# Cross-attention followed by causal self-attention with gated expert projections

A Trainium2 kernel in raw Bass, and a series of changes to it. Each change is traced through the code, then its result is given.

The kernel walks eight batches of four 128-row tiles, with eight slots per tile, one for each pair of experts; the first two and last two batches are unrolled and four run in a hardware loop. The tensor engine fills the PSUM banks `psT`, `psM`, `psO` and `psQ`, the scalar and vector engines split results into high and low parts that three products combine, Pool makes the powers and mask limits, and SP moves most of the data. `H` holds by turns a raw tile for the moments and the normalised rows that are transposed, and `X2` holds the residual rows of the tile being prepared. Each expert pair is projected into one of four `psQ` banks and added into `acc` under the gate weights in `RW`. Counting semaphores such as `moved`, `expert_added`, `h_ready` and `x2_in` order the engines.

## The inputs

The reference program's inputs, by name, type and shape:

~~~text
x: float32 [8, 512, 512]
ctx_1024: float32 [8, 77, 512]
mask_BxSxS2_bk1: bool [8, 512, 77]
L0_xattn_W_merge: float32 [512, 512]
L0_xattn_b_merge: float32 [512]
L0_ffn_sim_matrix: float32 [512, 16]
L0_ffn_gates: float32 [16]
L0_ffn_q_proj: float32 [16, 512, 64]
L0_ffn_k_proj: float32 [16, 512, 64]
L0_ffn_v_proj: float32 [16, 512, 64]
L0_ffn_o_proj: float32 [16, 64, 512]
~~~

## The kernel

This version passes the check below. Parts that the changes do not touch are left out, as marked.

~~~python
from contextlib import ExitStack
import concourse.bass as bass
from concourse import mybir
ALU = mybir.AluOpType
ACT = mybir.ActivationFunctionType
AX = mybir.AxisListType
F32 = mybir.dt.float32
F32R = mybir.dt.float32r
U8 = mybir.dt.uint8
U32 = mybir.dt.uint32
P = 128
NEG_INF = -1.0e9
CAUSAL_FILL = -1.0e30
LN_EPS = 1e-5
NORM_FLOOR = 1e-12
HEAD_SCALE = 0.125
LEAD = 17
LATE_QK = 2
QK_T_AT = ({15: 0, 18: 1, 31: 2, 34: 3},
           {15: 0, 18: 1, 26: 2, 32: 3})
SCORES_AT = ({18: 0, 20: 1, 34: 2, 36: 3},
             {18: 0, 20: 1, 28: 2, 33: 3})
INVERT_AT = ({19: 0, 21: 1, 35: 2, 37: 3},
            {19: 0, 21: 1, 29: 2, 34: 3})
PROBS_T_AT = ({21: 0, 23: 1, 37: 2, 39: 3},
              {21: 0, 23: 1, 30: 2, 34: 3})
SCALE_AT = ({20: 0, 22: 1, 36: 2, 38: 3}, {20: 0, 22: 1, 30: 2, 34: 3})
GATES_T_AT = {11: 0, 29: 1}
SPREAD_SLOT = 16
SPREAD_1_SLOT = 3
LAST_SPREAD_AT = {31: (0, 1), 34: (2,), 36: (3,)}
VALUES_AT = ({25: 0, 41: 1}, {25: 0, 35: 1})
MIX_AT = ({26: (0, 0), 27: (0, 1), 28: (0, 2), 29: (0, 3),
# ... lines 34 to 36 left out
MIX_LO_AT = tuple({k + 1: job for k, job in at.items()} for at in MIX_AT)
PROJECT_AT = ({k + 2: job + ((0, 1),) for k, job in MIX_AT[0].items()},
# ... lines 39 to 41 left out
STORE_Y_AT = ({31: 0, 33: 1, 47: 2, 48: 3}, {38: 0, 39: 1, 47: 2, 48: 3})
Y_AT = ({31: 0, 32: 1, 47: 2, 48: 3},
        {38: 0, 39: 1, 41: 2, 42: 3})
GATES_1_SLOT, GATES_3_SLOT = 0, 1
ADD_AT = {0: (), 1: (0, 1), 2: (2,), 3: (3,), 4: (4,), 5: (5,), 6: (6,), 7: (7,)}
SUM_SLOT, NORM_SLOT, H_T_SLOT = 2, 4, 6
X1_HIGH_SLOT, X1_MOMENTS_SLOT, X1_SCORE_SLOT, X1_INV_SLOT, X1_LOW_SLOT = 2, 3, 4, 5, 6
SLICE_SLOT = 6
G_AT = {17: 0, 19: 1, 21: 2, 23: 3}
G_OUT_AT = 24
CENTRE_AT, CTX_T_AT = 21, {22: (0,), 23: (2,)}
X1_LEAD = 5
WHOLE = 6
SCORE_4_SLOT, ATT_4_SLOT = 3, 4
WO_AT = {9 + 2 * n: n for n in range(8)}
WO_LOAD_AT = {5: 0, 11: 1}
RESID_SLOT = 25
class Seq:
    def __init__(self):
        self.base, self.k, self.static = 0, 0, 0
    def step(self):
        self.k += 1
        return self.base + self.k
    def now(self):
        return self.base + self.k
    def bank(self):
        return (self.static + self.k - 1) % 2
    def enter(self, turn, per):
        assert per % 2 == 0
        self.first = self.base + self.k
        self.base, self.static, self.k = self.first + per * turn, self.first, 0
    def leave(self, per, turns):
        assert self.k == per, (self.k, per)
        self.base = self.static = self.first + per * turns
        self.k = 0
def products(a, b):
    return ((a[0], b[0]), (a[0], b[1]), (a[1], b[0]))
def cross_attention_then_experts_kernel(nc, x, x_t, ctx_in, mask, merge_t, bias, sim, gates, w_qkv, w_o, out):
    B, S, D = x.shape
    C = ctx_in.shape[1]
    E = sim.shape[1]
    DH = w_qkv.shape[2] // E // 3
    TILES = S // P
    KC = D // P
    Q3 = 3 * DH
    PW = 2 * Q3
    PAIRS = E // 2
    SLOTS = TILES * PAIRS
    OC = E * DH // P
    CP = C + 1
    N_TILES = B * TILES
    W_COLS = w_qkv.shape[1] * w_qkv.shape[2]
    assert TILES == 4 and KC == 4 and PAIRS == 8 and DH == 64 and SLOTS == 32 and B == 8 and CP % 2 == 0
    x2_dram = nc.dram_tensor("x2_scratch", (B, S, D), F32, kind="Internal").ap()
    gates_dram = nc.dram_tensor("gates_scratch", (B, 2, E, 2 * P), F32, kind="Internal").ap()
    merge_dram = nc.dram_tensor("merge_scratch", (TILES, 2, P, D), F32, kind="Internal").ap()
    whole = ExitStack()
    with whole:
        def sb(name, shape, dt=F32):
            return whole.enter_context(nc.sbuf_tensor(name, shape, dt))
        def ps(name):
            return whole.enter_context(nc.psum_tensor(name, [P, 512], F32))
        def sem(name):
            return whole.enter_context(nc.semaphore(name))
        def pair(name, shape):
            return (sb(name + "_hi", shape, F32R), sb(name + "_lo", shape, F32R))
        W_CHUNK = E + W_COLS // KC
        with ExitStack() as under:
            def raw(name, shape):
                return under.enter_context(nc.sbuf_tensor(name, shape, F32))
# ... lines 112 to 117 left out
            XT = [raw(f"XT{p}", [P, D]) for p in range(2)]
# ... lines 119 to 122 left out
        V = pair("V", [P, TILES, 2, DH])
# ... lines 124 to 130 left out
        G = (sb("G_hi", [CP, D], F32R), G_lo_over)
# ... lines 132 to 140 left out
        MASK = sb("MASK", [P, X1_LEAD, C], U8)
# ... lines 142 to 155 left out
        H = sb("H", [P, D])
# ... lines 157 to 168 left out
        RW = sb("RW", [P, TILES, E])
# ... lines 170 to 231 left out
        ctx_raw_in, ctx_dumped, centred = sem("ctx_raw_in"), sem("ctx_dumped"), sem("centred")
        merge_in, G_part, G_hi, G_lo = sem("merge_in"), sem("G_part"), sem("G_hi"), sem("G_lo")
        cs_in, cs_hi, cs_lo = sem("cs_in"), sem("cs_hi"), sem("cs_lo")
        x2_in, st_x2 = sem("x2_in"), sem("st_x2")
        res_in = [sem(f"res_in{p}") for p in range(2)]
        y_out = [sem(f"y_out{p}") for p in range(2)]
        stats_ready = sem("stats_ready")
        pow_done, norm_done = sem("pow_done"), sem("norm_done")
        h_ready = sem("h_ready")
        moved, moved_hi, moved_lo = sem("moved"), sem("moved_hi"), sem("moved_lo")
        qkv_summed, expert_added = sem("qkv_summed"), sem("expert_added")
        nat_ready = sem("nat_ready")
        v_hi, v_lo = sem("v_hi"), sem("v_lo")
# ... lines 245 to 247 left out
        mix_hi, mix_lo, mix_used = sem("mix_hi"), sem("mix_lo"), sem("mix_used")
        st_gates = sem("st_gates")
        spread_in, last_in = sem("spread_in"), [sem(f"last_in{u}") for u in range(4)]
        mix_made = sem("mix_made")
        even_projected, y_ready = sem("even_projected"), sem("y_ready")
        gate_in_ready, gate_exp_ready, rw_ready = sem("gate_in_ready"), sem("gate_exp_ready"), sem("rw_ready")
        own_done = sem("own_done")
        MOVES, HIS, OWN_STEPS = 24, 14, 4 * (3 + 5) + 4
        LOOP = B - 4
        PLACED = 32
        def bodies(eng, body, seqs):
            body(0, True, False)
            body(1, True, True)
            with eng.Fori(0, LOOP) as n:
                for s, per in seqs:
                    s.enter(n, per)
                body(n + 2, True, True)
                for s, per in seqs:
                    s.leave(per, LOOP)
            body(B - 2, True, True)
            body(B - 1, True, True)
            body(B, False, True)
        def is_first(b):
            return isinstance(b, int) and b == 0
        def live(n, limit_n):
            return not isinstance(n, int) or n < limit_n
        def first_tile(b, j):
            return is_first(b) and j == 0
        def is_whole(t1):
            return isinstance(t1, int) and t1 < WHOLE
        def job_lists(k, b, qkv, lead):
            j, g = divmod(k, PAIRS)
            prepare = qkv and live(TILES * b + j + 1, N_TILES)
            cross = qkv and live(TILES * b + j + X1_LEAD, N_TILES)
            own = k >= LEAD
            return j, g, prepare, cross, (qkv if own else lead), (b if own else b - 1)
        def first_col(g):
            return E if g == 0 else 0
        def last_batch(ab):
            return isinstance(ab, int) and ab == B - 1
# ... lines 288 to 291 left out
        def tile_copies(k, b, qkv, lead):
            late = k <= LATE_QK
            if not (lead if late else qkv):
                return None
            return QK_T_AT[last_batch(b - 1 if late else b)].get(SLOTS + k if late else k)
# ... lines 297 to 307 left out
        def score_bank(i, ab):
            return psQ[0] if i == 3 and last_batch(ab) else psM
# ... lines 310 to 328 left out
        with nc.Block() as block:
            @block.sync
            def _(sp):
# ... lines 332 to 346 left out
                def load_slice(b, j):
                    rows = ctx_in[bass.ds(b, 1), :, j * P:(j + 1) * P].rearrange("a c d -> c (a d)")
                    sp.dma_start(cs_raw[0:C, :], rows).then_inc(cs_in, 16)
                def keep_x2(t):
                    sp.wait_ge(stats_ready, t + 1)
                    sp.dma_start(row(x2_dram, t), X2[:]).then_inc(st_x2, 16)
                def load_x2(t):
# ... lines 354 to 418 left out
                def body(b, qkv, lead):
                    for k in range(SLOTS):
                        j, g, prepare, cross, attn, ab = job_lists(k, b, qkv, lead)
                        t = TILES * b + j
                        if cross and g == 0 and not (is_first(b) and j == 0):
                            load_xt(t, (j + 1) % 2)
                        for work in bank_jobs(k, b, qkv, lead):
                            n = moves.step()
                            if work == "gates":
                                gates_moved = n
                            if work == "h" and cross and live(t + X1_LEAD + 1, N_TILES):
                                load_x1(t + X1_LEAD + 1, (j + 2) % TILES, n)
                        if qkv and k in G_AT:
                            n = TILES * b + G_AT[k] + 1
                            if live(n, N_TILES - TILES):
                                load_merge(n, (G_AT[k] + 1) % TILES)
                        if prepare and g == SUM_SLOT + 1:
                            keep_x2(t + 1)
                            if live(t + 2, N_TILES):
                                load_slice(b + (j + 2) // TILES, (j + 2) % TILES)
                            if j == 2 and live(b + 2, B):
                                sp.dma_start(ctx_raw[0:C, :], ctx_in[bass.ds(b + 2, 1)].rearrange(
                                    "b c d -> (b c) d")).then_inc(ctx_raw_in, 16)
                        if prepare and g == NORM_SLOT + 1 and live(t + 2, N_TILES):
                            load_x2(t + 2)
                        if is_first(b) and qkv and k in WO_LOAD_AT:
                            h = WO_LOAD_AT[k]
                            sp.dma_start(Wo_raw[:, h * OC // 2:(h + 1) * OC // 2, :],
                                         w_o[:, h * OC // 2:(h + 1) * OC // 2, :]).then_inc(ld_wo[h], 16)
                        if is_first(b) and qkv and k == 9:
                            sp.wait_ge(st_merge, 32 * TILES)
                            load_merge(0, 0)
                        if qkv and k - 1 in GATES_T_AT:
                            store_gates(b, GATES_T_AT[k - 1], gates_moved)
                        if lead and qkv and k == SPREAD_1_SLOT:
                            load_spread(b - 1, 1)
                        if attn and last_batch(ab):
                            for u in LAST_SPREAD_AT.get(k if qkv else SLOTS + k, ()):
                                load_last_spread(u)
                        if attn and job(STORE_Y_AT, k, b) is not None:
                            store_y(ab, job(STORE_Y_AT, k, b))
                        if lead and k == (5 if qkv else 8):
                            load_resid(b - 1, 2)
                            load_resid(b - 1, 3)
                        if qkv and k == RESID_SLOT:
                            load_resid(b, 0)
                            load_resid(b, 1)
# ... lines 466 to 469 left out
            def _(pool):
                pool.memset(ones_f, 1.0).then_inc(pool_init, 1)
                pool.wait_ge(pool_init, 1)
                pool.affine_select(out=ident[:], in_=ones_f, compare_op=ALU.is_equal, fill=0.0, base=0,
                                   pattern=[[-1, P]], channel_multiplier=1).then_inc(pool_init, 1)
                pool.memset(neg_half[:], -0.5).then_inc(pool_init, 1)
                pool.memset(eps[:], LN_EPS).then_inc(pool_init, 1)
                pool.memset(half_e, -0.5).then_inc(pool_init, 1)
                pool.wait_ge(pool_init, 5)
                def limits(t1, q, p):
                    pool.drain()
                    pool.tensor_scalar(room[:], MASK[:, q, :], -1.0, -3.0e38, ALU.add, ALU.mult)
                    pool.drain()
                    pool.tensor_scalar(limit[p][:], room[:], NEG_INF, None, ALU.add).then_inc(limit_ready, 1)
                def x1_power(t1, p):
                    pool.wait_ge(x1_var_ready, t1 + 1)
                    pool.tensor_tensor(x1_scale[p][:], x1_var[p][:], neg_half[:, 0:1], ALU.pow
                                       ).then_inc(x1_scale_ready, 1)
                def powers(t, p, padded=False):
                    pool.wait_ge(stats_ready, t + 1)
                    if not padded:
                        pool.tensor_tensor(pow_tmp[:, 0:1], mv[:, 1:2], eps[:], ALU.add)
# ... lines 492 to 533 left out
                def body(b, qkv, lead):
                    for k in range(SLOTS):
                        j, g, prepare, cross, attn, ab = job_lists(k, b, qkv, lead)
                        t = TILES * b + j
                        t1, p1 = t + X1_LEAD, (j + 1) % 2
                        if prepare and g == SUM_SLOT:
                            powers(t + 1, (j + 1) % 2, padded=first_tile(b, j))
                        if cross and g == X1_MOMENTS_SLOT:
                            pool.wait_ge(x1_in, 32 * (t1 - X1_LEAD + 1))
                            pool.wait_ge(x1_max_ready, t1 - 1)
                            if first_tile(b, j):
                                limits(t1, (j + 1) % TILES, p1)
                                x1_power(t1, p1)
                            else:
                                x1_power(t1, p1)
                                limits(t1, (j + 1) % TILES, p1)
                bodies(pool, body, [])
            @block.scalar
            def _(act):
                moves = Seq()
                def centre(src, dump, n):
                    act.activation(dump, src, ACT.Copy, scale=-1.0 / D, accum_out=ctx_mean[:, 0:1]).then_inc(ctx_dumped, 1)
                    act.wait_ge(ctx_dumped, n + 1)
                    act.activation(src, src, ACT.Identity, bias=ctx_mean[:, 0:1]).then_inc(centred, 1)
# ... lines 558 to 570 left out
                def copy_rows(p):
                    act.wait_ge(moved, moves.step())
                    act.activation(hT[p][0][:], psT[moves.bank()][:], ACT.Copy).then_inc(moved_hi, 1)
                def turned_high(t1, p):
                    act.wait_ge(xt_in, 16 * (t1 - X1_LEAD + 1))
                    act.activation(hT[p][0][:], XT[p][:], ACT.Copy).then_inc(xt_hi, 1)
                def x1_exp(t1, p):
                    act.wait_ge(x1_max_ready, t1 + 1)
                    act.activation(sc[p][:], sc[p][:], ACT.Exp, bias=x1_max[p][:, 0:1], accum_out=x1_sum[p][:]
                                   ).then_inc(x1_exp_done, 1)
                def x1_high(t1, q, p, batch):
                    act.wait_ge(x1_inv_ready, t1 + 1)
                    if q == 0 and not is_first(batch):
                        act.wait_ge(G_part, TILES * batch)
                    act.activation(att[0][:, q, 0:C], sc[p][:], ACT.Copy, scale=x1_inv[p][:, 0:1]).then_inc(att_hi, 1)
                def slice_high(t):
                    act.wait_ge(cs_in, 16 * (t + 1))
                    act.activation(cs[0][0:C, :], cs_raw[0:C, :], ACT.Copy).then_inc(cs_hi, 1)
                def w_high(g):
                    act.wait_ge(ld_w[g], 16)
                    act.activation(Wv[0][:, :, w_cols(g)], W_raw[:, :, w_cols(g)], ACT.Copy).then_inc(w_hi, 1)
                def merge_high(n):
                    act.wait_ge(ld_merge[n], 16)
                    act.activation(merge_first[0][n], merge_raw[:, n, :], ACT.Copy).then_inc(merge_hi, 1)
                def G_high(n):
                    act.wait_ge(G_part, TILES * (n + 1))
                    act.activation(G[0][0:C, :], psO[0:C, :], ACT.Copy).then_inc(G_hi, 1)
                def load_spread(b, h):
                    gate = gates_dram[bass.ds(b, 1), h].rearrange("a e l -> (a e) l")
# ... lines 600 to 613 left out
                act.wait_ge(ld_bias, 16)
                act.activation(bias_hi, bias_f, ACT.Copy).then_inc(bias_made, 1)
                moves.step()
                x1_exp(0, 0)
# ... lines 618 to 631 left out
                act.wait_ge(ld_gates, 16)
                act.activation(gate_e, gate_e, ACT.Exp, scale=-1.0).then_inc(gate_e_made, 1)
                act.wait_ge(dve_init, 1)
                slice_high(0)
# ... lines 636 to 639 left out
                act.wait_ge(sim_normed, 1)
                act.activation(simn[0], sim_f, ACT.Copy).then_inc(sim_hi, 1)
                moves.step()
                w_high(1)
# ... lines 644 to 650 left out
                def body(b, qkv, lead):
                    for k in range(SLOTS):
# ... lines 653 to 657 left out
                        if qkv and is_first(b) and k == PAIRS:
                            act.wait_ge(pool_init, 8)
                            act.activation(ident_r[:], ident[:], ACT.Copy).then_inc(const_ready, 1)
                            act.activation(causal_r[:], causal_f, ACT.Copy).then_inc(const_ready, 1)
                        if qkv and is_first(b) and k in WO_AT:
                            n = WO_AT[k]
                            act.wait_ge(ld_wo[2 * n // OC], 16)
                            act.activation(Wo[0][:, n, :], Wo_raw[:, n, :], ACT.Copy).then_inc(wo_hi, 1)
                        if qkv and k == SPREAD_SLOT:
                            load_spread(b, 0)
                        if attn and job(SCALE_AT, k, b) is not None:
                            i = job(SCALE_AT, k, b)
                            rows = probs[i % 2][:, 0:(i + 1) * P]
                            act.wait_ge(inv_made, TILES * ab + i + 1)
                            act.activation(rows, rows, ACT.Copy, scale=p_inv[i % 2][:, 0:1]).then_inc(probs_scaled, 1)
                        if attn and job(PROBS_T_AT, k, b) is not None:
                            i = job(PROBS_T_AT, k, b)
# ... lines 675 to 677 left out
                            act.activation(keys_of(probsT[i // 2][0], i),
                                           psT[moves.bank()][:, 0:(i + 1) * P].rearrange("p (s l) -> p s l", l=P),
                                           ACT.Copy).then_inc(moved_hi, 1)
                        if cross and g == X1_HIGH_SLOT and not is_whole(t1):
                            turned_high(t1, p1)
                        if prepare and g == SUM_SLOT:
                            moves.step()
                        if cross and g == X1_SCORE_SLOT and not first_tile(b, j):
                            moves.step()
                        if prepare and g == H_T_SLOT:
                            copy_rows((j + 1) % 2)
                        if first_tile(b, j) and g == H_T_SLOT:
                            moves.step()
                        i = tile_copies(k, b, qkv, lead)
                        if i is not None:
                            bt = b - 1 if k <= LATE_QK else b
                            act.wait_ge(moved, moves.step())
                            if not isinstance(b, int) or bt >= 1:
                                act.wait_ge(scored, TILES * bt)
                                act.wait_ge(valued, 2 * bt)
                            src = psT[moves.bank()][:, 0:2 * P].rearrange("p (a s) -> p a s", a=2)
                            act.activation(qkT[:, :, i * P:(i + 1) * P], src, ACT.Copy).then_inc(moved_hi, 1)
                            act.activation(V[0][:, i, :, :], v_twice(i), ACT.Copy).then_inc(v_hi, 1)
                        if qkv and k in GATES_T_AT:
                            moves.step()
# ... lines 703 to 723 left out
                        if attn and job(VALUES_AT, k, b) is not None:
                            h = job(VALUES_AT, k, b)
                            act.wait_ge(valued, 2 * ab + h + 1)
                            act.activation(attT[:], value_bank(h, ab)[:, 0:2 * P], ACT.Copy).then_inc(attT_out, 1)
                        if qkv and g == GATES_1_SLOT:
                            act.wait_ge(gate_in_ready, t + 1)
                            act.activation(gate_exp[:], logit[:], ACT.Exp, bias=gate_bias[:, 0:1]
                                           ).then_inc(gate_exp_ready, 1)
                        if qkv and is_first(b) and k == SCORE_4_SLOT:
                            x1_exp(TILES, 0)
                        if qkv and is_first(b) and k == ATT_4_SLOT:
                            x1_high(TILES, 0, 0, 1)
                        if cross and g == (PAIRS - 1 if first_tile(b, j) else X1_SCORE_SLOT):
                            x1_exp(t1, p1)
                        if cross and g == (PAIRS - 1 if first_tile(b, j) else X1_INV_SLOT):
                            x1_high(t1, q1, p1, b + (j + X1_LEAD) // TILES)
                        if qkv and g == SLICE_SLOT and live(t + 2, N_TILES):
                            slice_high(t + 2)
                bodies(act, body, [(moves, MOVES)])
            @block.vector
            def _(dve):
                own, moves, his = Seq(), Seq(), Seq()
                def link(ins):
                    ins.then_inc(own_done, 1)
                    dve.wait_ge(own_done, own.step())
                def lo(dst, cols, dst_hi, view=None):
                    moves.step()
# ... lines 751 to 754 left out
                def low_rows(p):
                    lo(hT[p][1][:], slice(0, D), hT[p][0][:])
                def turned_low(t1, p):
                    dve.wait_ge(xt_hi, t1 - WHOLE + 1)
                    dve.tensor_tensor(hT[p][1][:], XT[p][:], hT[p][0][:].bitcast(F32), ALU.subtract).then_inc(xt_lo, 1)
# ... lines 760 to 762 left out
                def x1_moments(t1, p, tile):
                    dve.bn_stats(x1_stats[:], tile)
                    dve.drain()
                    dve.bn_aggr(x1_mv[:], x1_stats[:])
                    dve.drain()
                    if not isinstance(t1, int) or t1 >= 2:
                        dve.wait_ge(x1_scale_ready, t1 - 1)
                    dve.tensor_scalar(x1_var[p][:], x1_mv[:, 1:2], LN_EPS, float(D), ALU.add, ALU.mult
                                      ).then_inc(x1_var_ready, 1)
                def x1_limit(t1, p):
                    dve.wait_ge(moved, moves.step())
                    bank = psT[moves.bank()]
                    if is_whole(t1):
                        dve.wait_ge(x1_scale_ready, t1 + 1)
                        dve.wait_ge(limit_ready, t1 + 1)
                        dve.scalar_tensor_tensor(out=sc[p][:], in0=bank[:, 0:C], scalar=x1_scale[p][:, 0:1],
                                                 in1=limit[p][:], op0=ALU.mult, op1=ALU.min).then_inc(moved_lo, 1)
                    else:
                        dve.tensor_copy(sc[p][:], bank[:, CP:CP + C])
                        dve.drain()
                        dve.tensor_tensor(sc[p][:], bank[:, 0:C], sc[p][:], ALU.add).then_inc(moved_lo, 1)
                        dve.drain()
                        dve.wait_ge(x1_scale_ready, t1 + 1)
                        dve.wait_ge(limit_ready, t1 + 1)
                        dve.scalar_tensor_tensor(out=sc[p][:], in0=sc[p][:], scalar=x1_scale[p][:, 0:1],
                                                 in1=limit[p][:], op0=ALU.mult, op1=ALU.min)
                    dve.drain()
                    dve.tensor_reduce(x1_max[p][:], sc[p][:], AX.X, ALU.max, negate=True).then_inc(x1_max_ready, 1)
                def x1_invert(t1, p):
                    dve.wait_ge(x1_exp_done, t1 + 1)
                    dve.reciprocal(x1_inv[p][:], x1_sum[p][:]).then_inc(x1_inv_ready, 1)
                def x1_low(t1, q, p):
                    dve.wait_ge(att_hi, t1 + 1)
                    dve.scalar_tensor_tensor(out=att[1][:, q, 0:C], in0=sc[p][:], scalar=x1_inv[p][:, 0:1],
                                             in1=att[0][:, q, 0:C].bitcast(F32), op0=ALU.mult, op1=ALU.subtract
                                             ).then_inc(att_lo, 1)
                def slice_low(t):
                    dve.wait_ge(cs_hi, t + 1)
                    dve.tensor_tensor(cs[1][0:C, :], cs_raw[0:C, :], cs[0][0:C, :].bitcast(F32), ALU.subtract
                                      ).then_inc(cs_lo, 1)
                def w_low(g):
                    dve.wait_ge(w_hi, g + 1)
                    cols = w_cols(g)
                    dve.tensor_tensor(Wv[1][:, :, cols], W_raw[:, :, cols], Wv[0][:, :, cols].bitcast(F32),
                                      ALU.subtract).then_inc(w_lo, 1)
# ... lines 808 to 814 left out
                def add_x2(t):
                    n = moves.step()
                    dve.wait_ge(moved, n)
                    if t is not None:
                        dve.wait_ge(x2_in, 16 * t)
                    dve.tensor_tensor(X2[:], psT[moves.bank()][:], X2[:], ALU.add).then_inc(moved_lo, 1)
                    return n
                def row_stats(n, padded=False):
# ... lines 823 to 826 left out
                    if padded:
                        dve.drain()
                        last = dve.tensor_scalar(pow_tmp[:, 0:1], mv[:, 1:2], LN_EPS, None, ALU.add)
                    last.then_inc(stats_ready, 1)
                def normalise(t, p):
                    dve.wait_ge(pow_done, t + 1)
                    dve.tensor_scalar(H[:], X2[:], mv[:, 0:1], pow_out[p][:, 0:1], ALU.subtract, ALU.mult
                                      ).then_inc(h_ready, 1)
# ... lines 835 to 839 left out
                def gates_1(t):
                    link(dve.max(top[:], logit[:]))
                    dve.tensor_scalar(gate_bias[:], top[:, 0:1], -1.0, 0.0, ALU.mult, ALU.min).then_inc(gate_in_ready, 1)
                    dve.max_index(top_at[:], top[:], logit[:])
                    link(dve.tensor_scalar(none_open[:], top[:, 0:1], 0.0, -1.0, ALU.is_le, ALU.mult))
                    link(dve.tensor_scalar(spare[:], top_at[:, 0:2], -float(E), none_open[:, 0:1], ALU.add, ALU.mult))
                def gates_3(t, j):
                    dve.wait_ge(gate_exp_ready, t + 1)
                    link(dve.scalar_tensor_tensor(out=weight[:], in0=logit[:], scalar=0.0, in1=gate_exp[:],
                                                  op0=ALU.is_gt, op1=ALU.mult))
                    for n in range(2):
                        link(dve.scalar_tensor_tensor(out=weight[:], in0=rev[:], scalar=spare[:, n:n + 1], in1=weight[:],
                                                      op0=ALU.is_equal, op1=ALU.add))
                    link(dve.tensor_reduce(gate_sum[:], weight[:], AX.X, ALU.add))
                    link(dve.reciprocal(gate_inv[:], gate_sum[:]))
                    dve.tensor_scalar(RW[:, j, :], weight[:], gate_inv[:, 0:1], None, ALU.mult).then_inc(rw_ready, 1)
                def add_experts(b, j, g):
                    n = SLOTS * b + PAIRS * j + g
                    dve.wait_ge(qkv_summed, n + 1)
                    if g == 0:
                        dve.wait_ge(rw_ready, TILES * b + j + 1)
                    for e in range(2):
                        src = psQ[g % 4][:, first_col(g) + e * Q3:first_col(g) + (e + 1) * Q3]
                        w = RW[:, j, 2 * g + e:2 * g + e + 1]
                        if g == 0:
                            dve.tensor_scalar(acc[e][:], src, w, None, ALU.mult).then_inc(expert_added, 1)
                        else:
                            dve.wait_ge(expert_added, 2 * n + e - 1)
                            dve.scalar_tensor_tensor(out=acc[e][:], in0=src, scalar=w, in1=acc[e][:],
                                                     op0=ALU.mult, op1=ALU.add).then_inc(expert_added, 1)
                dve.memset(ctxT[:].bitcast(F32), 0.0)
                for part in range(2):
                    dve.memset(att[part][:].bitcast(F32), 0.0)
                dve.memset(cs[0][:].bitcast(F32), 1.0)
                dve.memset(cs[1][:].bitcast(F32), 0.0).then_inc(dve_init, 1)
                dve.wait_ge(pool_init, 5)
# ... lines 876 to 922 left out
                low_ctx()
                normalise(0, 0)
                w_low(0)
                low_rows(0)
                for g in range(1, 4):
                    w_low(g)
                slice_low(1)
                def body(b, qkv, lead):
                    for k in range(SLOTS):
                        j, g, prepare, cross, attn, ab = job_lists(k, b, qkv, lead)
                        t = TILES * b + j
                        tp = j % 2
                        t1, p1, q1 = t + X1_LEAD, (j + 1) % 2, (j + 1) % TILES
                        if attn and job(INVERT_AT, k, b) is not None:
                            i = job(INVERT_AT, k, b)
# ... lines 938 to 942 left out
                        if qkv and g == GATES_1_SLOT:
                            dve.wait_ge(qkv_summed, SLOTS * b + k + 1)
                            read_logits(t, tp)
                            gates_1(t)
                        if qkv and g == GATES_3_SLOT:
                            gates_3(t, j)
                        if first_tile(b, j) and g == PAIRS - 1:
                            x1_limit(t1, p1)
                        for n in ADD_AT[g] if qkv else []:
                            add_experts(b, j, n)
                        if first_tile(b, j):
                            if g < 3:
                                w_low(g + 4)
                            if g == SCORE_4_SLOT:
                                normalise(1, 1)
                                x1_limit(TILES, 0)
                                w_low(PAIRS - 1)
                            if g == ATT_4_SLOT:
                                x1_invert(TILES, 0)
                                low_rows(1)
# ... lines 963 to 969 left out
                        if qkv and g == PAIRS - 1:
                            dve.wait_ge(expert_added, 2 * (SLOTS * b + k + 1))
                            qk_of = [a[:, 0:2 * DH].rearrange("p (a d) -> p a d", a=2).unsqueeze(2).broadcast_to(
                                [P, 2, 2, DH]) for a in acc]
                            dve.tensor_tensor(nat[tp][:, 0:4 * DH].rearrange("p (a r d) -> p a r d", a=2, r=2),
                                              qk_of[0], qk_of[1], ALU.add).then_inc(nat_ready, 1)
                            dve.tensor_tensor(nat[tp][:, 4 * DH:5 * DH], acc[0][:, 2 * DH:Q3], acc[1][:, 2 * DH:Q3],
                                              ALU.add).then_inc(nat_ready, 1)
                        if qkv and is_first(b) and k in WO_AT:
                            n = WO_AT[k]
# ... lines 980 to 1001 left out
                            lo(keys_of(probsT[i // 2][1], i), None, keys_of(probsT[i // 2][0], i),
                               lambda bank: bank[:, 0:(i + 1) * P].rearrange("p (s l) -> p s l", l=P))
                        if cross and g == X1_HIGH_SLOT and not is_whole(t1):
                            turned_low(t1, p1)
                        if prepare and g == SUM_SLOT:
                            x2_moved = add_x2(t + 1)
                        if cross and g == X1_SCORE_SLOT and not first_tile(b, j):
                            x1_limit(t1, p1)
                        if prepare and g == H_T_SLOT and not first_tile(b, j):
                            low_rows((j + 1) % 2)
                        n = tile_copies(k, b, qkv, lead)
                        if n is not None:
                            bt = b - 1 if k <= LATE_QK else b
                            cols = slice(n * P, (n + 1) * P)
                            moves.step()
# ... lines 1017 to 1040 left out
                        if attn and job(MIX_AT, k, b) is not None:
# ... lines 1042 to 1048 left out
                            dve.tensor_tensor(pair_of, pair_of, attT[:].unsqueeze(1).broadcast_to([P, 2, 2 * P]), ALU.mult
                                              ).then_inc(mix_made, 1)
                        if prepare and g == SUM_SLOT:
                            row_stats(x2_moved, padded=first_tile(b, j))
                        if cross and g == X1_MOMENTS_SLOT and not first_tile(b, j):
                            dve.wait_ge(x1_in, 32 * (t + 1))
                            x1_moments(t1, p1, H[:])
                        if cross and g == (PAIRS - 1 if first_tile(b, j) else X1_INV_SLOT):
                            x1_invert(t1, p1)
                        if prepare and g == NORM_SLOT and not first_tile(b, j):
                            normalise(t + 1, 1 - tp)
                        if cross and g == X1_LOW_SLOT and not first_tile(b, j):
                            x1_low(t1, q1, p1)
                        if qkv and g == SLICE_SLOT and live(t + 2, N_TILES):
                            slice_low(t + 2)
                bodies(dve, body, [(own, OWN_STEPS), (moves, MOVES), (his, HIS)])
            @block.tensor
            def _(pe):
# ... lines 1067 to 1075 left out
                def move_rows(tile, ready, value):
                    bank = next_bank(ready, value)
                    for c in range(KC):
                        last = pe.transpose(bank[:, c * P:(c + 1) * P], tile[:, c * P:(c + 1) * P], ident[:])
                    last.then_inc(moved, 1)
                def move_ctx(tile, n, chunks=(0, 2)):
                    for c in chunks:
                        bank = ctx_bank(next_bank(centred, n + 1, has_high=not (isinstance(n, int) and n == 0)))
                        for s in range(2):
                            last = pe.transpose(bank[:, s, :], tile[:, (c + s) * P:(c + s + 1) * P], ident[0:C, 0:C])
                        last.then_inc(moved, 1)
# ... lines 1087 to 1095 left out
                def x1_whole_score(n):
                    if n < X1_LEAD:
                        bank = next_bank(ld_xt[n], 16, has_high=False)
                        tile = xt_first[n]
                    else:
                        bank = next_bank(xt_in, 16 * (n - X1_LEAD + 1), has_high=False)
                        tile = xt_next
                    if n == 0:
                        pe.wait_ge(moved_lo, 2)
                    if n == TILES:
                        pe.wait_ge(whole_ctx, 2)
                    for c in range(KC):
                        last = pe.matmul(bank[:, 0:C], tile[:, c * P:(c + 1) * P], ctx_f[n // TILES][:, c, 0:C],
                                         start=(c == 0), stop=(c == KC - 1))
                    last.then_inc(moved, 1)
                def sum_G(q, chunk):
                    for n, (a, w) in enumerate(products(att, chunk)):
                        last = pe.matmul(psO[0:CP, :], a[:, q, :], w, start=(q == 0 and n == 0),
                                         stop=(q == TILES - 1 and n == 2))
                    last.then_inc(G_part, 1)
                def sum_x2(t, b):
                    pe.wait_ge(G_lo, b + 1)
                    bank = next_bank(cs_lo, t + 1, has_high=False)
                    for n, (a, w) in enumerate(products(cs, G)):
                        last = pe.matmul(bank[:], a[:], w[:], start=(n == 0), stop=(n == 2))
                    last.then_inc(moved, 1)
                pe.wait_ge(pool_init, 2)
                move_ctx(ctx_first[0], 0)
                for n in range(TILES):
                    x1_whole_score(n)
                pe.wait_ge(sim_squared, 1)
                pe.matmul(psM[:, 0:E], ones_f, sim_sq[:, 0, :], start=True, stop=True).then_inc(sim_summed, 1)
                for q in range(TILES):
                    pe.wait_ge(merge_lo, q + 1)
                    pe.wait_ge(att_lo, q + 1)
                    sum_G(q, [part[q] for part in merge_first])
                pe.wait_ge(bias_placed, PLACED)
                sum_x2(0, 0)
                move_ctx(ctx_first[1], 1)
                move_rows(H, h_ready, 1)
                since_h, since_qk = [0], [0]
                def body(b, qkv, lead):
                    qk_moved = {2: moves.now() - since_qk[0]}
                    probs_moved = {}
                    for k in range(SLOTS):
                        j, g, prepare, cross, attn, ab = job_lists(k, b, qkv, lead)
                        t = TILES * b + j
                        tp = j % 2
                        if qkv:
                            n = SLOTS * b + k
                            if k == 0:
                                pe.wait_ge(moved_lo, moves.now() - since_h[0])
                            elif g == 0:
                                pe.wait_ge(moved_lo, h_moved)
                            if is_first(b) and k == 0:
                                pe.wait_ge(sim_lo, 1)
                            if is_first(b) and k < PAIRS:
                                pe.wait_ge(w_lo, k + 1)
                            if not isinstance(b, int) or n >= 4:
                                pe.wait_ge(expert_added, 2 * (n - 3))
                            for c in range(KC):
                                for m, (a, w) in enumerate(products(hT[tp], Wv)):
                                    last = pe.matmul(psQ[g % 4][:, 0:first_col(g) + PW], a[:, c * P:(c + 1) * P],
                                                     w[:, c, E + g * PW - first_col(g):E + (g + 1) * PW],
                                                     start=(c == 0 and m == 0), stop=(c == KC - 1 and m == 2))
                            last.then_inc(qkv_summed, 1)
# ... lines 1162 to 1240 left out
                        if attn and job(PROJECT_AT, k, b) is not None:
                            h, u, parts = job(PROJECT_AT, k, b)
                            h2 = 2 * ab + h
                            if u == 0 and parts[0] == 0:
                                pe.wait_ge(wo_lo, OC)
                                pe.wait_ge(attT_out, h2 + 1)
                                if h == 0:
                                    pe.wait_ge(G_lo, min(ab + 2, B) if isinstance(ab, int) else ab + 2)
                                elif not last_batch(ab):
                                    pe.wait_ge(y_ready, 2 * h2 - 1)
# ... lines 1251 to 1266 left out
_OUTS = [((8, 512, 512), 'float32')]
def kernel(x, ctx_1024, mask_BxSxS2_bk1, L0_xattn_W_merge, L0_xattn_b_merge, L0_ffn_sim_matrix, L0_ffn_gates,
# ... lines 1269 to 1273 left out
    E, D, DH = L0_ffn_q_proj.shape
    def rows_on_partitions(w):
        return w.reshape(-1, 128, w.shape[-1]).transpose(1, 0, 2)
# ... lines 1277 to 1292 left out
    for name, a in laid.items():
        a = _np.ascontiguousarray(a)
        arrays[f"in_{name}"] = a
        args.append(nc.dram_tensor(f"in_{name}", a.shape, _mybir.dt.from_np(a.dtype), kind="ExternalInput").ap())
    for i, (shape, dtype) in enumerate(_OUTS):
        dt = _mybir.dt.from_np(_np.dtype(dtype))
        args.append(nc.dram_tensor(f"out_{i}", shape, dt, kind="ExternalOutput").ap())
# ... lines 1300 to 1303 left out
~~~

## The check

Each version is built for the chip and then run in the instruction-level simulator with its race detector on. The run must end, and the outputs must be finite and agree with the reference within bounds. A version can fail by a data race (a PSUM bank conflict among them), a semaphore race, a deadlock, NaN or inf, wrong values, a read of memory that it has not written, or a refusal by the build. The simulator fills memory that was never written with NaN and refuses most reads of bytes that still belong to an earlier tile.

## Change 1, to the kernel above

~~~diff
--- before.py
+++ after.py
@@ -251,7 +251,7 @@
         mix_made = sem("mix_made")
         even_projected, y_ready = sem("even_projected"), sem("y_ready")
         gate_in_ready, gate_exp_ready, rw_ready = sem("gate_in_ready"), sem("gate_exp_ready"), sem("rw_ready")
-        own_done = sem("own_done")
+        own_done, pair_scaled = sem("own_done"), sem("pair_scaled")
         MOVES, HIS, OWN_STEPS = 24, 14, 4 * (3 + 5) + 4
         LOOP = B - 4
         PLACED = 32
@@ -541,7 +541,8 @@
                         if cross and g == X1_MOMENTS_SLOT:
                             pool.wait_ge(x1_in, 32 * (t1 - X1_LEAD + 1))
                             pool.wait_ge(x1_max_ready, t1 - 1)
-                            if first_tile(b, j):
+                            if is_first(b):
+                                pool.tensor_tensor(room[:, 0:1], neg_half[:, 0:1], eps[:], ALU.add)
                                 limits(t1, (j + 1) % TILES, p1)
                                 x1_power(t1, p1)
                             else:
@@ -688,6 +689,7 @@
                             copy_rows((j + 1) % 2)
                         if first_tile(b, j) and g == H_T_SLOT:
                             moves.step()
+                            x1_high(TILES, 0, 0, 1)
                         i = tile_copies(k, b, qkv, lead)
                         if i is not None:
                             bt = b - 1 if k <= LATE_QK else b
@@ -729,10 +731,13 @@
                             act.wait_ge(gate_in_ready, t + 1)
                             act.activation(gate_exp[:], logit[:], ACT.Exp, bias=gate_bias[:, 0:1]
                                            ).then_inc(gate_exp_ready, 1)
+                        if first_tile(b, j) and g == GATES_3_SLOT:
+                            act.wait_ge(rw_ready, 1)
+                            for e in range(2):
+                                act.activation(acc[e][:], psQ[0][:, first_col(0) + e * Q3:first_col(0) + (e + 1) * Q3],
+                                               ACT.Copy, scale=RW[:, 0, e:e + 1]).then_inc(pair_scaled, 1)
                         if qkv and is_first(b) and k == SCORE_4_SLOT:
                             x1_exp(TILES, 0)
-                        if qkv and is_first(b) and k == ATT_4_SLOT:
-                            x1_high(TILES, 0, 0, 1)
                         if cross and g == (PAIRS - 1 if first_tile(b, j) else X1_SCORE_SLOT):
                             x1_exp(t1, p1)
                         if cross and g == (PAIRS - 1 if first_tile(b, j) else X1_INV_SLOT):
@@ -864,9 +869,14 @@
                         if g == 0:
                             dve.tensor_scalar(acc[e][:], src, w, None, ALU.mult).then_inc(expert_added, 1)
                         else:
-                            dve.wait_ge(expert_added, 2 * n + e - 1)
+                            onto_scaled = first_tile(b, j) and g == 1
+                            if onto_scaled:
+                                dve.wait_ge(pair_scaled, 2)
+                            else:
+                                dve.wait_ge(expert_added, 2 * n + e - 1)
                             dve.scalar_tensor_tensor(out=acc[e][:], in0=src, scalar=w, in1=acc[e][:],
-                                                     op0=ALU.mult, op1=ALU.add).then_inc(expert_added, 1)
+                                                     op0=ALU.mult, op1=ALU.add
+                                                     ).then_inc(expert_added, 3 if onto_scaled and e == 0 else 1)
                 dve.memset(ctxT[:].bitcast(F32), 0.0)
                 for part in range(2):
                     dve.memset(att[part][:].bitcast(F32), 0.0)
@@ -948,10 +958,13 @@
                             gates_3(t, j)
                         if first_tile(b, j) and g == PAIRS - 1:
                             x1_limit(t1, p1)
+                        if first_tile(b, j) and g < 2:
+                            w_low(g + 4)
                         for n in ADD_AT[g] if qkv else []:
-                            add_experts(b, j, n)
+                            if not (first_tile(b, j) and n == 0):
+                                add_experts(b, j, n)
                         if first_tile(b, j):
-                            if g < 3:
+                            if g == 2:
                                 w_low(g + 4)
                             if g == SCORE_4_SLOT:
                                 normalise(1, 1)
@@ -1005,6 +1018,8 @@
                             turned_low(t1, p1)
                         if prepare and g == SUM_SLOT:
                             x2_moved = add_x2(t + 1)
+                        if prepare and g == NORM_SLOT and is_first(b) and j > 0:
+                            normalise(t + 1, 1 - tp)
                         if cross and g == X1_SCORE_SLOT and not first_tile(b, j):
                             x1_limit(t1, p1)
                         if prepare and g == H_T_SLOT and not first_tile(b, j):
@@ -1055,7 +1070,7 @@
                             x1_moments(t1, p1, H[:])
                         if cross and g == (PAIRS - 1 if first_tile(b, j) else X1_INV_SLOT):
                             x1_invert(t1, p1)
-                        if prepare and g == NORM_SLOT and not first_tile(b, j):
+                        if prepare and g == NORM_SLOT and not is_first(b):
                             normalise(t + 1, 1 - tp)
                         if cross and g == X1_LOW_SLOT and not first_tile(b, j):
                             x1_low(t1, q1, p1)
@@ -1151,7 +1166,9 @@
                                 pe.wait_ge(sim_lo, 1)
                             if is_first(b) and k < PAIRS:
                                 pe.wait_ge(w_lo, k + 1)
-                            if not isinstance(b, int) or n >= 4:
+                            if is_first(b) and k == 4:
+                                pe.wait_ge(pair_scaled, 2)
+                            elif not isinstance(b, int) or n >= 4:
                                 pe.wait_ge(expert_added, 2 * (n - 3))
                             for c in range(KC):
                                 for m, (a, w) in enumerate(products(hT[tp], Wv)):
~~~

This hands the first expert pair's scaling in the first tile to the scalar engine under a new semaphore `pair_scaled`, and moves `w_low`, `x1_high`, `normalise` and `limits` calls in batch 0. Two things are to be checked: whether `pair_scaled` and the recounted `expert_added` order every use of `acc` and `psQ[0]`, and whether `normalise` runs exactly once per prepared tile with `H` free.

`gates_3` raises `rw_ready` to 1 behind slot 0's wait for `qkv_summed` 1, and the scalar engine waits `act.wait_ge(rw_ready, 1)` before it reads `psQ[0]` and writes `acc[0]` and `acc[1]`. Both additions of pair 1 wait for `pair_scaled` 2, then step `expert_added` by 3 and by 1. Pair 2 awaits exactly 3 and 4 as `2 * n + e - 1`; pairs 2 to 7 add 12 more, so the sums into `nat` find their 16. The matmul at `k == 4`, which refills `psQ[0]`, waits for `pair_scaled` 2. Every use is ordered.

Tile 1 is normalised at `SCORE_4_SLOT`. In batch 0 the earlier line serves `j > 0`, and the later line serves `not is_first(b)`, so each tile has one call. At slot 2 `add_x2` waits for a `moved` count beyond the preceding transposes of `H`, and the Trainium skill, "TensorE: Matmul & The Clock Gate", has matmuls complete in program order. `x1_moments` reads `H` at slot 3 and drains. At slot 4 `H` is free. With `limits` ahead of `x1_power`, Pool's wait for `x1_max_ready` at `t1 - 1` still covers the last read of `limit[p]`, by `x1_limit(t1 - 2)`.

Verdict: it passes the check.

Result: the version passed the check.

## Change 2, on top of change 1

~~~diff
--- before.py
+++ after.py
@@ -1166,9 +1166,7 @@
                                 pe.wait_ge(sim_lo, 1)
                             if is_first(b) and k < PAIRS:
                                 pe.wait_ge(w_lo, k + 1)
-                            if is_first(b) and k == 4:
-                                pe.wait_ge(pair_scaled, 2)
-                            elif not isinstance(b, int) or n >= 4:
+                            if not isinstance(b, int) or n >= 4:
                                 pe.wait_ge(expert_added, 2 * (n - 3))
                             for c in range(KC):
                                 for m, (a, w) in enumerate(products(hT[tp], Wv)):
~~~

This removes the tensor engine's special wait on `pair_scaled` at `k == 4` of the first batch, leaving the general wait on `expert_added`. Two things are to be checked: whether `expert_added` can reach 2 only after both scalar-engine reads of `psQ[0]` have ended, and whether the addition that raises it there can run without the matmul at `k == 4`.

Pair 0 of the first tile is skipped by `if not (first_tile(b, j) and n == 0)`, so the first step of `expert_added` is pair 1's addition for `e == 0`, and it adds 3. That addition stands behind `dve.wait_ge(pair_scaled, 2)`. Each of the two activations that read `psQ[0]` steps `pair_scaled` by 1, and the Trainium skill, "PSUM — Partial Sum Buffer", states that engine-attached updates fire on completion. At `k == 4` the general wait asks for `2 * (n - 3)` = 2. The count goes from 0 to 3, so passing it means that both reads have ended.

The raising addition reads `psQ[1]` and waits for `qkv_summed` 2, which the matmul at `k == 1` gives; the tensor engine issues that three slots before `k == 4`. The scaling needs `rw_ready` 1, which needs `qkv_summed` 1 and the exponential that the scalar engine runs at slot 0. All of these come from slots 0 and 1, so the wait closes no circle. At `k == 5` the wait for 4 is met by the second addition.

Verdict: it passes the check.

Result: the version passed the check.

## Change 3, to the kernel above

~~~diff
--- before.py
+++ after.py
@@ -56,6 +56,7 @@
 WO_AT = {9 + 2 * n: n for n in range(8)}
 WO_LOAD_AT = {5: 0, 11: 1}
 RESID_SLOT = 25
+BUSY = {"ctx": 16, "score": 4, "G": 3, "stats": 20, "rows": 10}
 class Seq:
     def __init__(self):
         self.base, self.k, self.static = 0, 0, 0
@@ -1119,20 +1120,29 @@
                     for n, (a, w) in enumerate(products(cs, G)):
                         last = pe.matmul(bank[:], a[:], w[:], start=(n == 0), stop=(n == 2))
                     last.then_inc(moved, 1)
+                def keep_busy(turns):
+                    for _ in range(turns):
+                        pe.transpose(psQ[3][:, 0:P], ident[:], ident[:])
                 pe.wait_ge(pool_init, 2)
+                keep_busy(BUSY["ctx"])
                 move_ctx(ctx_first[0], 0)
+                keep_busy(BUSY["score"])
                 for n in range(TILES):
                     x1_whole_score(n)
+                    keep_busy(BUSY["score"])
                 pe.wait_ge(sim_squared, 1)
                 pe.matmul(psM[:, 0:E], ones_f, sim_sq[:, 0, :], start=True, stop=True).then_inc(sim_summed, 1)
                 for q in range(TILES):
                     pe.wait_ge(merge_lo, q + 1)
                     pe.wait_ge(att_lo, q + 1)
                     sum_G(q, [part[q] for part in merge_first])
+                    keep_busy(BUSY["G"])
                 pe.wait_ge(bias_placed, PLACED)
                 sum_x2(0, 0)
                 move_ctx(ctx_first[1], 1)
+                keep_busy(BUSY["stats"])
                 move_rows(H, h_ready, 1)
+                keep_busy(BUSY["rows"])
                 since_h, since_qk = [0], [0]
                 def body(b, qkv, lead):
                     qk_moved = {2: moves.now() - since_qk[0]}
~~~

This adds `keep_busy`, which issues runs of transposes of `ident` into `psQ[3]` at several points of the tensor engine's prologue, without semaphores. Two things are to be checked: whether no other instruction reads or writes `psQ[3]` unordered with these transposes, and whether the sum that `sum_G` holds open in `psO` keeps its partial result across the transposes issued between its parts.

`ps` makes each PSUM tensor `[P, 512]` in F32, 2 KiB per partition, which is one bank. The prologue's other matmuls go to `psM`, to `psO` and to the `psT` banks that `x1_limit` and `add_x2` read. `psQ[3]` is first read by `add_experts` for pair 3, behind `qkv_summed` 4, which the matmul at `k == 3` gives. That matmul follows every added transpose on the same engine, and the Trainium skill, "TensorE: Matmul & The Clock Gate", has matmuls, of which a transpose is one, complete in program order. It opens with `start=(c == 0 and m == 0)` and overwrites columns 0 to 383, which include the transposes' 128. `ident` is complete at `pe.wait_ge(pool_init, 2)`, ahead of the first one.

`sum_G` issues 12 matmuls into `psO`, with `start` only at `q == 0 and n == 0`. The skill's "PSUM — Partial Sum Buffer" confines the clearing of accumulate bits to the bank of the instruction's own output. The three transposes after each part touch `psQ[3]` alone, so `psO` keeps its sum. They step no semaphore, so every count stands.

Verdict: it passes the check.

Result: the version passed the check.

## Change 4, on top of change 1

~~~diff
--- before.py
+++ after.py
@@ -1070,7 +1070,7 @@
                             x1_moments(t1, p1, H[:])
                         if cross and g == (PAIRS - 1 if first_tile(b, j) else X1_INV_SLOT):
                             x1_invert(t1, p1)
-                        if prepare and g == NORM_SLOT and not is_first(b):
+                        if prepare and g == NORM_SLOT and not first_tile(b, j):
                             normalise(t + 1, 1 - tp)
                         if cross and g == X1_LOW_SLOT and not first_tile(b, j):
                             x1_low(t1, q1, p1)
~~~

This changes the condition on the later `normalise(t + 1, 1 - tp)` call from `not is_first(b)` to `not first_tile(b, j)`. Two things are to be checked: whether each prepared tile still gets exactly one `normalise` and one step of `h_ready`, and whether every write of `H` is ordered against the tensor engine's transposes of `H`.

In batch 0 with `j > 0`, slot 4 meets both `is_first(b) and j > 0` on the earlier line and `not first_tile(b, j)` on the later one. With `j` = 1, `normalise(2, 0)` therefore runs twice. `h_ready` stood at 2 after rows 0 and 1; the first call makes it 3 and the second 4, so one prepared tile takes two steps.

`X2` decides. SP issues `load_x2(3)` at `NORM_SLOT + 1`, and `add_x2(3)` waits for it as `16 * t` = 48 on `x2_in`. The load may overwrite `X2` only after `normalise(2, 0)` has read it, which a step of `h_ready` marks. In the version it starts from, a fourth step of `h_ready` comes only behind that `add_x2(3)`, so the load cannot await it; three steps must release it, and the first `normalise(2, 0)` gives the third. The second call waits only for `pow_done`, already met, and its queue last waited for 32 on `x2_in`. Nothing orders its read of `X2` against the load's write.

Its write of `H` is likewise unordered against the transposes that the third step released, but the instruction reads `X2` before it writes. The read races with the DMA.

Verdict: it fails with a data race.

Result: the version failed with a data race.

~~~text
RaceCondition: Single-core race (core 0)
READ(X2) without proper synchronization with prior op WRITE(X2) that updates x2_in to 48, but this READ only waited on x2_in >= 32. The prior op is SDMA packets on HWDGE queue of SP (qSPDynamicHW) engines 0,1,2,3,4,5,6,7,8,9,10,11,12,13,14,15 (#55 on engine 0).
Prior Instruction I-128 :  SP DMACopy wait:S[h_ready]>=3 out=[dt.float32@X2_set:[[512, 128], [1, 512]]] in=[dt.float32@in_x_set+196608:[[512, 128], [1, 512]]] queue=qSPDynamicHW mode=Copy oob_is_err=True cce_op=AluOpType.bypass single_packet=False ant_dge_precooked=True  update:S[x2_in]+=16
[cut]
~~~

## Change 5, on top of change 1

~~~diff
--- before.py
+++ after.py
@@ -541,8 +541,7 @@
                         if cross and g == X1_MOMENTS_SLOT:
                             pool.wait_ge(x1_in, 32 * (t1 - X1_LEAD + 1))
                             pool.wait_ge(x1_max_ready, t1 - 1)
-                            if is_first(b):
-                                pool.tensor_tensor(room[:, 0:1], neg_half[:, 0:1], eps[:], ALU.add)
+                            if first_tile(b, j):
                                 limits(t1, (j + 1) % TILES, p1)
                                 x1_power(t1, p1)
                             else:
@@ -936,7 +935,6 @@
                 low_rows(0)
                 for g in range(1, 4):
                     w_low(g)
-                slice_low(1)
                 def body(b, qkv, lead):
                     for k in range(SLOTS):
                         j, g, prepare, cross, attn, ab = job_lists(k, b, qkv, lead)
@@ -960,6 +958,8 @@
                             x1_limit(t1, p1)
                         if first_tile(b, j) and g < 2:
                             w_low(g + 4)
+                        if first_tile(b, j) and g == 1:
+                            slice_low(1)
                         for n in ADD_AT[g] if qkv else []:
                             if not (first_tile(b, j) and n == 0):
                                 add_experts(b, j, n)
@@ -1018,7 +1018,7 @@
                             turned_low(t1, p1)
                         if prepare and g == SUM_SLOT:
                             x2_moved = add_x2(t + 1)
-                        if prepare and g == NORM_SLOT and is_first(b) and j > 0:
+                        if prepare and g == NORM_SLOT and not first_tile(b, j):
                             normalise(t + 1, 1 - tp)
                         if cross and g == X1_SCORE_SLOT and not first_tile(b, j):
                             x1_limit(t1, p1)
@@ -1070,8 +1070,6 @@
                             x1_moments(t1, p1, H[:])
                         if cross and g == (PAIRS - 1 if first_tile(b, j) else X1_INV_SLOT):
                             x1_invert(t1, p1)
-                        if prepare and g == NORM_SLOT and not is_first(b):
-                            normalise(t + 1, 1 - tp)
                         if cross and g == X1_LOW_SLOT and not first_tile(b, j):
                             x1_low(t1, q1, p1)
                         if qkv and g == SLICE_SLOT and live(t + 2, N_TILES):
~~~

This limits the `limits`-first order to the first tile without the extra `room` write, moves `slice_low(1)` into that tile, and uses the earlier `normalise` position in all batches. Two things are to be checked: whether `slice_low(1)` reads `cs_raw` before its reload and steps `cs_lo` without a circular wait, and whether `normalise` at its new position finds `pow_done` reachable and `H` free.

In tile 0 `slice_low(1)` stands at slot 1 and `add_x2(1)` at slot 2. SP reloads `cs_raw` behind `keep_x2(1)`, which waits for `stats_ready` 2. `row_stats` gives that after `add_x2(1)`, whose sum `sum_x2` issues only behind `cs_lo` 2, so the reading of `cs_raw` has ended. Ahead of `slice_low(1)` the vector engine awaits `qkv_summed` 1 and `gate_exp_ready` 1, which come from slot 0, while `cs_lo` 2 serves the sum taken at slot 2. No circle forms.

`normalise(t + 1, 1 - tp)` waits for `pow_done` at `t + 2`. Pool's `powers(t + 1, ...)` comes first in slot 2 and needs `stats_ready` at `t + 2`, raised in the vector engine's slot 2. Pool's work before it, for the preceding tile, awaits `x1_max_ready` at `t + 3`, given by `x1_limit(t + 2)`, three tiles back, and `x1_var_ready` at `t + 5`, given by `x1_moments(t + 4)` ahead of this tile. So `pow_done` is reachable before slot 4's own `x1_limit`. `x1_moments` reads `H` at slot 3 and drains, and `add_x2` at slot 2 waits for a `moved` count beyond the preceding transposes. `H` is free, and each tile keeps one call.

Verdict: it passes the check.

Result: the version passed the check.

## Change 6, on top of change 5

~~~diff
--- before.py
+++ after.py
@@ -541,12 +541,9 @@
                         if cross and g == X1_MOMENTS_SLOT:
                             pool.wait_ge(x1_in, 32 * (t1 - X1_LEAD + 1))
                             pool.wait_ge(x1_max_ready, t1 - 1)
-                            if first_tile(b, j):
-                                limits(t1, (j + 1) % TILES, p1)
-                                x1_power(t1, p1)
-                            else:
-                                x1_power(t1, p1)
-                                limits(t1, (j + 1) % TILES, p1)
+                            pool.tensor_tensor(room[:, 0:1], neg_half[:, 0:1], eps[:], ALU.add)
+                            limits(t1, (j + 1) % TILES, p1)
+                            x1_power(t1, p1)
                 bodies(pool, body, [])
             @block.scalar
             def _(act):
@@ -1164,9 +1161,7 @@
                                 pe.wait_ge(sim_lo, 1)
                             if is_first(b) and k < PAIRS:
                                 pe.wait_ge(w_lo, k + 1)
-                            if is_first(b) and k == 4:
-                                pe.wait_ge(pair_scaled, 2)
-                            elif not isinstance(b, int) or n >= 4:
+                            if not isinstance(b, int) or n >= 4:
                                 pe.wait_ge(expert_added, 2 * (n - 3))
                             for c in range(KC):
                                 for m, (a, w) in enumerate(products(hT[tp], Wv)):
~~~

This makes Pool write `room[:, 0:1]` and call `limits` before `x1_power` in every tile where `cross` holds, and drops the tensor engine's `pair_scaled` wait at `k == 4`. Two things are to be checked: whether the added `room` write is ordered against the neighbouring accesses of `room` in `limits`, and whether `expert_added` reaching 2 implies that the scalar engine has finished reading `psQ[0]`.

In each such tile Pool writes `room[:, 0:1]`; `limits` then drains, overwrites all of `room[:]`, drains again and reads it into `limit[p]`. The two writes are separated by the first drain and the last write from its read by the second. The preceding tile's read of `room` stands earlier on the same queue, and the drains in `powers`, which Pool runs at slot 2 of each such tile, come between that read and the new write. `x1_limit` awaits `x1_scale_ready` and `limit_ready` both at `t1 + 1`, so either order of the two calls serves it. The last read of `limit[p]`, by `x1_limit(t1 - 2)`, has ended at Pool's wait for `x1_max_ready` at `t1 - 1`, so `limits` does not need the wait in `x1_power` ahead of it. `x1_moments` asks only for `x1_scale_ready` at `t1 - 1`, so it does not wait for this tile's `x1_power`.

Pair 0 of the first tile takes no `add_experts`, so `expert_added` first moves, from 0 to 3, with pair 1's addition for `e == 0`. That addition waits for `pair_scaled` 2, one step on completion of each scalar-engine read of `psQ[0]`. The matmul at `k == 4` waits for 2, so both reads have ended.

Verdict: it passes the check.

Result: the version passed the check.

## Change 7, on top of change 3

~~~diff
--- before.py
+++ after.py
@@ -1136,7 +1136,6 @@
                     pe.wait_ge(merge_lo, q + 1)
                     pe.wait_ge(att_lo, q + 1)
                     sum_G(q, [part[q] for part in merge_first])
-                    keep_busy(BUSY["G"])
                 pe.wait_ge(bias_placed, PLACED)
                 sum_x2(0, 0)
                 move_ctx(ctx_first[1], 1)
~~~

This removes the `keep_busy(BUSY["G"])` call that followed each `sum_G` in the prologue, and leaves the other `keep_busy` calls. Two things are to be checked: whether the four `sum_G` calls accumulate in `psO` under the `merge_lo` and `att_lo` waits alone, and whether the remaining transposes into `psQ[3]` are ordered against every other use of that bank.

Each `sum_G` follows `pe.wait_ge(merge_lo, q + 1)` and `pe.wait_ge(att_lo, q + 1)`; `x1_low` raises `att_lo` after its own wait for `att_hi`, so both parts of `att` are complete. The four calls issue 12 matmuls into `psO[0:CP, :]`. Only the one at `q == 0 and n == 0` has `start`, and the other 11 find the bits set and add, as the Trainium skill's "PSUM — Partial Sum Buffer" describes. The matmuls complete in program order on one engine, so the removed transposes separated nothing that needed it. `G_part` reaches 4, the count that `G_high(0)` awaits.

The remaining calls issue 16, 4, four times 4, 20 and 10 transposes, 66 in all, before `body`. They write `psQ[3][:, 0:P]` behind `pe.wait_ge(pool_init, 2)`, which covers `ident`. The next write of that bank is the matmul at `k == 3`, later on the same engine and opened with `start`. `add_experts` for pair 3 reads it behind `qkv_summed` 4, which that matmul gives. Every use is ordered.

Verdict: it passes the check.

Result: the version passed the check.
